# Trip schedule of the per-batch output-projection products in the first phase of a fused linear-attention and FFN kernel

A Trainium2 kernel in Tile, reviewed for correctness before it was run.

## The reference

~~~python
import numpy as np
import jax
import jax.numpy as jnp
def _softmax(x, axis=-1):
    return jax.nn.softmax(x, axis=axis)
def _gelu(x):
    return jax.nn.gelu(x, approximate=True)
def _silu(x):
    return jax.nn.silu(x)
def _sigmoid(x):
    return jax.nn.sigmoid(x)
def _layernorm(x, axis=-1, eps=1e-05):
    m = jnp.mean(x, axis=axis, keepdims=True)
    v = jnp.var(x, axis=axis, keepdims=True)
    return (x - m) / jnp.sqrt(v + eps)
def _scatter_add(tgt, idx, src, axis=0):
    return tgt.at[idx].add(src)
def _segment_sum(src, seg, n):
    return jax.ops.segment_sum(src, seg, n)
kernel_name = 'mk_seq_postln_d1_jaxref_r2_f7d420'
def setup_inputs(seed: int=0):
    np.random.seed(seed)
    _w = jnp.asarray
    def _L0_attn_setup():
        import jax, jax.numpy as jnp
        import numpy as np
        DIM = 512
        NUM_HEAD = 16
        DIM_HEAD = DIM // NUM_HEAD
        RMS_EPS = 1.1920929e-07
        EPS_LIN = 1e-06
        THETA = 10000.0
        def rmsnorm(x, g, eps=RMS_EPS):
            return x * jax.lax.rsqrt(jnp.mean(x * x, axis=-1, keepdims=True) + eps) * g
        def rope_cos_sin(seq_len, dim_head, dtype=jnp.float32):
            inv_freq = 1.0 / THETA ** (jnp.arange(0, dim_head, 2, dtype=dtype) / dim_head)
            t = jnp.arange(seq_len, dtype=dtype)
            freqs = jnp.outer(t, inv_freq)
            return (jnp.cos(freqs), jnp.sin(freqs))
        def apply_rope(t, cos, sin):
            tr = t[..., 0::2]
            ti = t[..., 1::2]
            out_r = tr * cos - ti * sin
            out_i = tr * sin + ti * cos
            return jnp.stack([out_r, out_i], axis=-1).reshape(t.shape)
        key = jax.random.key(seed)
        ks = jax.random.split(key, 5)
        B, L = (4, 2048)
        x = jax.random.normal(ks[0], (B, L, DIM), dtype=jnp.float32)
        Wqkv = jax.random.normal(ks[1], (3 * DIM, DIM), dtype=jnp.float32) * 0.02
        bqkv = jax.random.normal(ks[2], (3 * DIM,), dtype=jnp.float32) * 0.02
        gq = jnp.ones((DIM,), dtype=jnp.float32)
        gk = jnp.ones((DIM,), dtype=jnp.float32)
        Wout = jax.random.normal(ks[3], (DIM, DIM), dtype=jnp.float32) * 0.02
        bout = jax.random.normal(ks[4], (DIM,), dtype=jnp.float32) * 0.02
        gout = jnp.ones((DIM,), dtype=jnp.float32)
        return {'x': x, 'Wqkv': Wqkv, 'bqkv': bqkv, 'gq': gq, 'gk': gk, 'Wout': Wout, 'bout': bout, 'gout': gout}
    _L0_attn_in = _L0_attn_setup()
    def _L0_ffn_setup():
        import jax, jax.numpy as jnp
        import numpy as np
        DIM = 512
        def _reference_tuple_inner(x, W_r, W_k, W_v, mu_r, mu_k):
            B, T, C = x.shape
            x_prev = jnp.concatenate([jnp.zeros((B, 1, C), x.dtype), x[:, :-1, :]], axis=1)
            xr = mu_r * x + (1.0 - mu_r) * x_prev
            xk = mu_k * x + (1.0 - mu_k) * x_prev
            r = jax.nn.sigmoid(jnp.einsum('btc,dc->btd', xr, W_r))
            k = jnp.einsum('btc,dc->btd', xk, W_k)
            k_act = jnp.square(jax.nn.relu(k))
            out = r * jnp.einsum('btc,dc->btd', k_act, W_v)
            new_state = x[:, -1, :]
            return (out, new_state)
        key = jax.random.key(seed)
        ks = jax.random.split(key, 6)
        B, T, C = (8, 1024, DIM)
        x = jax.random.normal(ks[0], (B, T, C), dtype=jnp.float32)
        s = 1.0 / np.sqrt(C)
        W_r = jax.random.uniform(ks[1], (C, C), jnp.float32, -s, s)
        W_k = jax.random.uniform(ks[2], (C, C), jnp.float32, -s, s)
        W_v = jax.random.uniform(ks[3], (C, C), jnp.float32, -s, s)
        mu_r = jax.random.uniform(ks[4], (C,), jnp.float32)
        mu_k = jax.random.uniform(ks[5], (C,), jnp.float32)
        return {'x': x, 'W_r': W_r, 'W_k': W_k, 'W_v': W_v, 'mu_r': mu_r, 'mu_k': mu_k}
    _L0_ffn_in = _L0_ffn_setup()
    _d = {'L0_attn_x': _L0_attn_in['x'], 'L0_attn_Wqkv': _L0_attn_in['Wqkv'], 'L0_attn_bqkv': _L0_attn_in['bqkv'], 'L0_attn_gq': _L0_attn_in['gq'], 'L0_attn_gk': _L0_attn_in['gk'], 'L0_attn_Wout': _L0_attn_in['Wout'], 'L0_attn_bout': _L0_attn_in['bout'], 'L0_attn_gout': _L0_attn_in['gout'], 'L0_ffn_W_r': _L0_ffn_in['W_r'], 'L0_ffn_W_k': _L0_ffn_in['W_k'], 'L0_ffn_W_v': _L0_ffn_in['W_v'], 'L0_ffn_mu_r': _L0_ffn_in['mu_r'], 'L0_ffn_mu_k': _L0_ffn_in['mu_k']}
    _x0 = _d['L0_attn_x']
    _d['L0_attn_x'] = jax.random.normal(jax.random.fold_in(jax.random.key(seed), 1), (16, 1024, 512), dtype=_x0.dtype)
    del _x0
    return _d
def reference(L0_attn_x, L0_attn_Wqkv, L0_attn_bqkv, L0_attn_gq, L0_attn_gk, L0_attn_Wout, L0_attn_bout, L0_attn_gout, L0_ffn_W_r, L0_ffn_W_k, L0_ffn_W_v, L0_ffn_mu_r, L0_ffn_mu_k):
    def _L0_attn_ref(x, Wqkv, bqkv, gq, gk, Wout, bout, gout):
        import jax, jax.numpy as jnp
        import numpy as np
        DIM = 512
        NUM_HEAD = 16
        DIM_HEAD = DIM // NUM_HEAD
        RMS_EPS = 1.1920929e-07
        EPS_LIN = 1e-06
        THETA = 10000.0
        def rmsnorm(x, g, eps=RMS_EPS):
            return x * jax.lax.rsqrt(jnp.mean(x * x, axis=-1, keepdims=True) + eps) * g
        def rope_cos_sin(seq_len, dim_head, dtype=jnp.float32):
            inv_freq = 1.0 / THETA ** (jnp.arange(0, dim_head, 2, dtype=dtype) / dim_head)
            t = jnp.arange(seq_len, dtype=dtype)
            freqs = jnp.outer(t, inv_freq)
            return (jnp.cos(freqs), jnp.sin(freqs))
        def apply_rope(t, cos, sin):
            tr = t[..., 0::2]
            ti = t[..., 1::2]
            out_r = tr * cos - ti * sin
            out_i = tr * sin + ti * cos
            return jnp.stack([out_r, out_i], axis=-1).reshape(t.shape)
        B, L, D = x.shape
        qkv = x @ Wqkv.T + bqkv
        q, k, v = jnp.split(qkv, 3, axis=-1)
        q = rmsnorm(q, gq)
        k = rmsnorm(k, gk)
        split = lambda t: t.reshape(B, L, NUM_HEAD, DIM_HEAD).transpose(0, 2, 1, 3)
        q, k, v = (split(q), split(k), split(v))
        cos, sin = rope_cos_sin(L, DIM_HEAD)
        cos = cos[None, None]
        sin = sin[None, None]
        q = apply_rope(q, cos, sin)
        k = apply_rope(k, cos, sin)
        qf = jax.nn.relu(q)
        kf = jax.nn.relu(k)
        vpad = jnp.concatenate([v, jnp.ones_like(v[..., :1])], axis=-1)
        vk = jnp.einsum('bhlp,bhld->bhpd', vpad, kf)
        res = jnp.einsum('bhpd,bhld->bhlp', vk, qf)
        attn = res[..., :-1] / (res[..., -1:] + EPS_LIN)
        attn = attn.transpose(0, 2, 1, 3).reshape(B, L, D)
        out = rmsnorm(attn @ Wout.T + bout, gout)
        return out
    def _L0_ffn_ref(x, W_r, W_k, W_v, mu_r, mu_k):
        import jax, jax.numpy as jnp
        import numpy as np
        DIM = 512
        def _reference_tuple_inner(x, W_r, W_k, W_v, mu_r, mu_k):
            B, T, C = x.shape
            x_prev = jnp.concatenate([jnp.zeros((B, 1, C), x.dtype), x[:, :-1, :]], axis=1)
            xr = mu_r * x + (1.0 - mu_r) * x_prev
            xk = mu_k * x + (1.0 - mu_k) * x_prev
            r = jax.nn.sigmoid(jnp.einsum('btc,dc->btd', xr, W_r))
            k = jnp.einsum('btc,dc->btd', xk, W_k)
            k_act = jnp.square(jax.nn.relu(k))
            out = r * jnp.einsum('btc,dc->btd', k_act, W_v)
            new_state = x[:, -1, :]
            return (out, new_state)
        return _reference_tuple_inner(x, W_r, W_k, W_v, mu_r, mu_k)[0]
    x = L0_attn_x
    x = _layernorm(x + _L0_attn_ref(x, L0_attn_Wqkv, L0_attn_bqkv, L0_attn_gq, L0_attn_gk, L0_attn_Wout, L0_attn_bout, L0_attn_gout), axis=-1)
    x = _layernorm(x + _L0_ffn_ref(x, L0_ffn_W_r, L0_ffn_W_k, L0_ffn_W_v, L0_ffn_mu_r, L0_ffn_mu_k), axis=-1)
    return x
_drawn_inputs = setup_inputs
def setup_inputs(seed=0):
    import zlib
    import numpy as np
    out = dict(_drawn_inputs(seed))
    spreads = {'L0_attn_gq': (1.0, 0.6), 'L0_attn_gk': (1.0, 0.6), 'L0_attn_gout': (1.0, 0.2)}
    factors = {'L0_ffn_mu_r': 7.822}
    for name, (base, spread) in spreads.items():
        noise = np.random.default_rng([zlib.crc32(name.encode()), seed]).standard_normal(out[name].shape)
        drawn = base * np.exp(spread * noise) if base else spread * noise
        out[name] = jnp.asarray(drawn.astype(out[name].dtype))
    for name, factor in factors.items():
        out[name] = (out[name] * factor).astype(out[name].dtype)
    return out
~~~

## The kernel before

This version produced NaN or inf:

~~~text
NonfiniteError: m_d14_11183 has 131072 nan elements, 100%
~~~

~~~python
from contextlib import ExitStack
import concourse.bass as bass
import concourse.tile as tile
from concourse import mybir
from concourse.masks import make_identity
from concourse._compat import with_exitstack
F32 = mybir.dt.float32
F32R = mybir.dt.float32r
BF16 = mybir.dt.bfloat16
AF = mybir.ActivationFunctionType
ALU = mybir.AluOpType
AX = mybir.AxisListType
P = 128
DIM = 512
NC_ = DIM // P
HEADS = 16
DH = 32
HH = DH // 2
VW = 2 * P + 2
HT = 512
NT = HT // P
RMS_EPS = 1.1920929e-07
EPS_LIN = 1e-06
LN_EPS = 1e-05
@with_exitstack
def kernel_body(
    ctx: ExitStack,
    tc: tile.TileContext,
    x: bass.AP,
    xt: bass.AP,
    wqkv: bass.AP,
    bqkv: bass.AP,
    gqk: bass.AP,
    wout: bass.AP,
    bout: bass.AP,
    gout: bass.AP,
    wr: bass.AP,
    wk: bass.AP,
    wv: bass.AP,
    mu_r: bass.AP,
    mu_k: bass.AP,
    cos_t: bass.AP,
    sin_t: bass.AP,
    out: bass.AP,
):
    nc = tc.nc
    V, S, G, T = nc.vector, nc.scalar, nc.gpsimd, nc.tensor
    N = x.shape[0]
    NB = N // 8
    NH = N // NT
    const = ctx.enter_context(tc.tile_pool(name="const", bufs=1))
    dram = ctx.enter_context(tc.tile_pool(name="dram", bufs=1, space=bass.MemoryType.DRAM))
    def f32(ap):
        return ap.bitcast(F32)
    q_d, m_d, ks_d = {}, {}, {}
    ident = const.tile([P, P], F32, name="ident")
    make_identity(nc, ident)
    rstd_all = const.tile([P, N, 2], F32, name="rstd_all")
    mhalf = const.tile([P, 2], F32, name="mhalf")
    V.memset(mhalf, -0.5)
    def rsqrt(dst, src):
        G.tensor_tensor(dst, src, mhalf[:, 0 : src.shape[1]], ALU.pow)
    w_f = {}
    for n in "krv":
        for h in "hl":
            w_f[n, h] = const.tile([P, NC_, DIM], F32R, name=f"w_{n}{h}")
    with ExitStack() as a_ctx:
        ca = a_ctx.enter_context(tc.tile_pool(name="consta", bufs=1))
        wa = a_ctx.enter_context(tc.tile_pool(name="worka", bufs=1))
        pa = a_ctx.enter_context(tc.tile_pool(name="psuma", bufs=1, space=bass.MemoryType.PSUM))
        xts, xh, xl = {}, {}, {}
        def load_xt(i):
            xts[i] = wa.tile([P, NC_, P], F32, tag="xt", bufs=2, name=f"xt{i}")
            nc.sync.dma_start(out=xts[i], in_=xt[i])
        def split_x(i):
            xh[i] = wa.tile([P, NC_, P], F32R, tag="xh", bufs=3, name=f"xh{i}")
            xl[i] = wa.tile([P, NC_, P], F32R, tag="xl", bufs=3, name=f"xl{i}")
            S.copy(xh[i], xts[i])
            V.tensor_sub(xl[i], xts[i], f32(xh[i]))
            xts.pop(i)
        load_xt(0)
        w_qkv = {h: ca.tile([P, NC_, 3 * DIM], F32R, name=f"wqkv_{h}") for h in "hl"}
        w_o = {h: ca.tile([P, NC_, DIM], F32R, name=f"wout_{h}") for h in "hl"}
        def split_w(dst, src, c, cols, lo, dma):
            w = wa.tile([P, DIM], F32, tag="wstage", bufs=2, name="wstage")
            dma.dma_start(out=w, in_=src[:, c, cols])
            S.copy(dst["h"][:, c, cols], w)
            lo.tensor_sub(dst["l"][:, c, cols], w, f32(dst["h"][:, c, cols]))
        split_x(0)
        for c in range(NC_):
            split_w(w_qkv, wqkv, c, slice(0, DIM), V, nc.sync)
            split_w(w_qkv, wqkv, c, slice(DIM, 2 * DIM), G, nc.scalar)
        for c in range(NC_):
            split_w(w_qkv, wqkv, c, slice(2 * DIM, 3 * DIM), (V, G)[c % 2], nc.scalar)
        load_xt(1)
        split_x(1)
        load_xt(2)
        b_qk = ca.tile([P, 2 * DIM], F32, name="b_qk")
        nc.scalar.dma_start(out=b_qk, in_=bqkv[0 : 2 * DIM].partition_broadcast(P))
        g_qk = ca.tile([P, 2 * DIM], F32, name="g_qk")
        nc.scalar.dma_start(out=g_qk, in_=gqk.partition_broadcast(P))
        cos = ca.tile([P, 8, HH], F32, name="cos")
        nc.scalar.dma_start(out=cos, in_=cos_t)
        sin = ca.tile([P, 8, HH], F32, name="sin")
        nc.scalar.dma_start(out=sin, in_=sin_t)
        bvm = ca.tile([P, NC_, P], F32, name="bvm")
        nc.scalar.dma_start(
            out=bvm.rearrange("p g n -> p (g n)"),
            in_=bqkv[2 * DIM : 3 * DIM].partition_broadcast(P),
        )
        mask = ca.tile([P, P], F32, name="mask")
        V.memset(mask, 0.0)
        for h in range(P // DH):
            V.memset(mask[h * DH : (h + 1) * DH, h * DH : (h + 1) * DH], 1.0)
        for g in range(NC_):
            V.tensor_mul(bvm[:, g, :], bvm[:, g, :], mask)
        state = {}
        ps_kv = {}
        def bank_a(name):
            return pa.tile([P, DIM], F32, tag="mm", bufs=4, name=name)
        def proj(i, j):
            ps = bank_a(f"ps{'qkv'[j]}{i}")
            cols = slice(j * DIM, (j + 1) * DIM)
            for c in range(NC_):
                for n, (a, b) in enumerate(((xh, "h"), (xh, "l"), (xl, "h"))):
                    T.matmul(
                        ps,
                        lhsT=a[i][:, c, :],
                        rhs=w_qkv[b][:, c, cols],
                        start=(c == 0 and n == 0),
                        stop=(c == NC_ - 1 and n == 2),
                    )
            return ps
        qks = {}
        def norm(i, ps):
            qk = wa.tile([P, 2 * DIM], F32, tag="qk", bufs=2, name=f"qk{i}")
            ss = wa.tile([P, 2], F32, tag="ss", bufs=3, name=f"ss{i}")
            junk = wa.tile([P, DIM], BF16, tag="junk", name=f"junk{i}")
            for j in range(2):
                cols = slice(j * DIM, (j + 1) * DIM)
                V.tensor_add(qk[:, cols], ps[j], b_qk[:, cols])
                S.activation(junk, qk[:, cols], AF.Square, accum_out=ss[:, j : j + 1])
            V.tensor_scalar(ss, ss, 1.0 / DIM, RMS_EPS, ALU.mult, ALU.add)
            rsqrt(rstd_all[:, i, :], ss)
            G.tensor_mul(qk, qk, g_qk)
            qks[i] = qk
        def rope(i):
            qk = qks.pop(i)
            t1 = wa.tile([P, 2 * DIM], F32, tag="t1", bufs=1, name=f"t1{i}")
            t2 = wa.tile([P, 2 * DIM], F32, tag="t2", bufs=1, name=f"t2{i}")
            ro = wa.tile([P, 2 * DIM], F32, tag="ro", bufs=2, name=f"ro{i}")
            def rows(tl):
                return tl.rearrange("p (h i) -> p h i", i=HH)
            def halves(tl):
                return tl.rearrange("p (h two i) -> p h two i", two=2, i=HH)
            def table(tb):
                return tb[:, i % 8, :].unsqueeze(1).to_broadcast([P, 4 * HEADS, HH])
            V.tensor_mul(rows(t1), rows(qk), table(cos))
            V.tensor_mul(rows(t2), rows(qk), table(sin))
            a1, a2, o = halves(t1), halves(t2), halves(ro)
            V.tensor_sub(o[:, :, 0, :], a1[:, :, 0, :], a2[:, :, 1, :])
            V.tensor_add(o[:, :, 1, :], a2[:, :, 0, :], a1[:, :, 1, :])
            q_d[i] = dram.tile([P, DIM], F32, name=f"q_d{i}")
            nc.sync.dma_start(out=q_d[i], in_=ro[:, 0:DIM])
            kh = wa.tile([P, DIM], F32R, tag="kh", bufs=3, name=f"kh{i}")
            kl = wa.tile([P, DIM], F32R, tag="kl", bufs=3, name=f"kl{i}")
            S.activation(kh, ro[:, DIM : 2 * DIM], AF.Relu)
            V.scalar_tensor_tensor(
                kl, ro[:, DIM : 2 * DIM], 0.0, f32(kh), ALU.max, ALU.subtract
            )
            return kh, kl
        def scale_v(i, ps):
            v = wa.tile([P, NC_, VW], F32R, tag="v", bufs=3, name=f"v{i}")
            rs = rstd_all[:, i, 1:2]
            pv = ps.rearrange("p (g n) -> p g n", g=NC_)
            vh, vl = v[:, :, 0:P], v[:, :, P + 2 : VW]
            S.activation(vh, pv, AF.Copy, scale=rs)
            V.scalar_tensor_tensor(vl, pv, rs, f32(vh), ALU.mult, ALU.subtract)
            rb = rs.unsqueeze(1).to_broadcast([P, NC_, 1])
            V.tensor_copy(v[:, :, P : P + 1], rb)
            V.tensor_sub(v[:, :, P + 1 : P + 2], rb, f32(v[:, :, P : P + 1]))
            return v
        def add_kv(i):
            kh, kl, v = state.pop(i)
            b, t = i // 8, i % 8
            if t == 0:
                ps_kv[b] = pa.tile([P, NC_, DIM], F32, tag="kv", bufs=1, name=f"pskv{b}")
            for g in range(NC_):
                cols = slice(g * P, (g + 1) * P)
                T.matmul(
                    ps_kv[b][:, g, 0:VW],
                    lhsT=kh[:, cols],
                    rhs=v[:, g, :],
                    start=(t == 0),
                    stop=False,
                    skip_group_check=True,
                )
                T.matmul(
                    ps_kv[b][:, g, 0 : P + 2],
                    lhsT=kl[:, cols],
                    rhs=v[:, g, 0 : P + 2],
                    start=False,
                    stop=(t == 7),
                    skip_group_check=True,
                )
        fin = {}
        def finish_a(b):
            ps = ps_kv.pop(b)
            kc = wa.tile([P, NC_], F32, tag="kc", name=f"kc{b}")
            V.reduce_sum(kc, ps[:, :, P : P + 2], AX.X)
            kv = wa.tile([P, NC_, P], F32, tag="kv", name=f"kv{b}")
            S.copy(kv, ps[:, :, P + 2 : VW])
            V.tensor_add(kv, kv, ps[:, :, 0:P])
            V.tensor_mul(kv, kv, mask.unsqueeze(1).to_broadcast([P, NC_, P]))
            ks_d[b] = dram.tile([NC_, P], F32, name=f"ks_d{b}")
            with nc.allow_non_contiguous_dma(reason="512 numbers"):
                nc.sync.dma_start(out=ks_d[b].rearrange("g p -> p g"), in_=kc)
            for g in range(NC_):
                V.scalar_tensor_tensor(
                    kv[:, g, :], bvm[:, g, :], kc[:, g : g + 1], kv[:, g, :], ALU.mult, ALU.add
                )
            fin[b] = kv
        def finish_b(b):
            kv = fin.pop(b)
            ps_t = bank_a(f"pskvt{b}").rearrange("p (g n) -> p g n", g=NC_)
            for g in range(NC_):
                T.transpose(ps_t[:, g, :], kv[:, g, :], ident)
            th = wa.tile([P, NC_, P], F32R, tag="kvth", name=f"kvth{b}")
            tl = wa.tile([P, NC_, P], F32R, tag="kvtl", name=f"kvtl{b}")
            S.copy(th, ps_t)
            V.tensor_sub(tl, ps_t, f32(th))
            fin[b] = th, tl
        def finish_c(b, g):
            th, tl = fin[b]
            if g == 0:
                m_d[b] = dram.tile([P, 2, NC_, DIM], F32, name=f"m_d{b}")
            ps = bank_a(f"psm{b}{g}")
            for n, (a, r) in enumerate(((th, "h"), (th, "l"), (tl, "h"))):
                T.matmul(ps, lhsT=a[:, g, :], rhs=w_o[r][:, g, :], start=(n == 0), stop=(n == 2))
            m = wa.tile([P, 2, DIM], F32R, tag="m", bufs=1, name=f"m{b}{g}")
            S.copy(m[:, 0, :], ps)
            V.tensor_sub(m[:, 1, :], ps, f32(m[:, 0, :]))
            nc.sync.dma_start(out=m_d[b][:, :, g, :], in_=f32(m))
        late = [(w_o, wout, c) for c in range(NC_)]
        for n, w in (("k", wk), ("r", wr), ("v", wv)):
            late += [({h: w_f[n, h] for h in "hl"}, w, c) for c in range(NC_)]
        v_s, k_s = {}, {}
        for i in range(N + 4):
            if i + 3 < N:
                load_xt(i + 3)
            b, t = divmod(i - 3, 8)
            if i < N:
                norm(i, [proj(i, 0), proj(i, 1)])
            if i + 2 < N:
                split_x(i + 2)
            if i - 3 >= 0 and t == 7:
                finish_a(b)
            if i < N:
                pv = proj(i, 2)
            if 0 <= i - 2 < N:
                add_kv(i - 2)
            if i - 4 >= 0 and (i - 4) % 8 == 7:
                finish_b((i - 4) // 8)
            if i - 13 >= 0 and (i - 13) % 8 < NC_ and i < N:
                finish_c((i - 13) // 8, (i - 13) % 8)
            if i == N + 3:
                for g in range(NC_):
                    finish_c(NB - 1, g)
            if 0 <= i - 1 < N:
                k_s[i - 1] = rope(i - 1)
            if i < N:
                v_s[i] = scale_v(i, pv)
            if 0 <= i - 1 < N:
                state[i - 1] = *k_s.pop(i - 1), v_s.pop(i - 1)
            if 1 <= i and late and i < N:
                d, w, c = late.pop(0)
                split_w(d, w, c, slice(0, DIM), G, nc.sync)
    cb = ctx.enter_context(tc.tile_pool(name="constb", reuse_waits="tile", bufs=1))
    wb = ctx.enter_context(tc.tile_pool(name="workb", reuse_waits="tile", bufs=1))
    pb = ctx.enter_context(tc.tile_pool(name="psumb", reuse_waits="tile", bufs=1, space=bass.MemoryType.PSUM))
    b_out = cb.tile([P, DIM], F32, name="b_out")
    nc.scalar.dma_start(out=b_out, in_=bout.partition_broadcast(P))
    g_out = cb.tile([P, DIM], F32, name="g_out")
    nc.scalar.dma_start(out=g_out, in_=gout.partition_broadcast(P))
    mu, omm = {}, {}
    for n, m in (("k", mu_k), ("r", mu_r)):
        mu[n] = cb.tile([P, NC_], F32, name=f"mu_{n}")
        nc.scalar.dma_start(out=mu[n], in_=m)
        omm[n] = cb.tile([P, NC_], F32, name=f"omm_{n}")
        V.tensor_scalar(omm[n], mu[n], -1.0, 1.0, ALU.mult, ALU.add)
    halo = cb.tile([P, NC_], F32, name="halo")
    xs, qs, qT, ms, ksb = {}, {}, {}, {}, {}
    def bank(name):
        return pb.tile([P, DIM], F32, tag="mm", bufs=5, name=name)
    def small(w, tag, name):
        return wb.tile([P, w], F32, tag=tag, bufs=4, name=name)
    def load_m(b, c):
        ms[b, c] = wb.tile([P, 2, DIM], F32R, tag="m", bufs=6, name=f"mb{b}{c}")
        nc.sync.dma_start(out=f32(ms[b, c]), in_=m_d[b][:, :, c, :])
        if c == 0:
            ksb[b] = wb.tile([P, DIM], F32, tag="ks", bufs=2, name=f"ksb{b}")
            nc.sync.dma_start(
                out=ksb[b], in_=ks_d[b].rearrange("g p -> (g p)").partition_broadcast(P)
            )
    def load_q(j):
        qs[j] = wb.tile([P, DIM], F32, tag="q", bufs=3, name=f"q{j}")
        nc.sync.dma_start(out=qs[j], in_=q_d[j])
    def load_x(j):
        xs[j] = wb.tile([P, DIM], F32, tag="x", bufs=11, name=f"x{j}")
        nc.sync.dma_start(out=xs[j], in_=x[j])
    def heads(tl):
        return tl.rearrange("p (h d) -> p h d", d=DH)
    def part_q(j):
        q = qs[j]
        pr = wb.tile([P, DIM], F32, tag="y", bufs=2, name=f"pr{j}")
        V.scalar_tensor_tensor(pr, q, 0.0, ksb[j // 8], ALU.max, ALU.mult)
        den = small(HEADS, "den", f"den{j}")
        V.reduce_sum(den, heads(pr), AX.X)
        rs = rstd_all[:, j, 0:1]
        V.tensor_scalar(den, den, rs, EPS_LIN, ALU.mult, ALU.add)
        V.reciprocal(den, den)
        V.tensor_scalar(den, den, rs, None, ALU.mult)
        V.scalar_tensor_tensor(
            heads(q), heads(q), 0.0, den.unsqueeze(2).to_broadcast([P, HEADS, DH]), ALU.max, ALU.mult
        )
    def part_qt(j):
        q = qs.pop(j)
        ps = pb.tile([P, NC_, P], F32, tag="qt", bufs=1, name=f"psqt{j}")
        for c in range(NC_):
            T.transpose(ps[:, c, :], q[:, c * P : (c + 1) * P], ident)
        th = wb.tile([P, NC_, P], F32R, tag="qth", bufs=2, name=f"qth{j}")
        tl = wb.tile([P, NC_, P], F32R, tag="qtl", bufs=2, name=f"qtl{j}")
        S.copy(th, ps)
        V.tensor_sub(tl, ps, f32(th))
        qT[j] = th, tl
    def product(ps, pairs, rows, cols):
        n = len(pairs)
        for c, (a, b) in enumerate(pairs):
            for k, (u, w) in enumerate(((0, 0), (0, 1), (1, 0))):
                T.matmul(
                    ps,
                    lhsT=a[u][:, rows],
                    rhs=b[w][:, cols],
                    start=(c == 0 and k == 0),
                    stop=(c == n - 1 and k == 2),
                )
    every = slice(0, DIM)
    def part_m(j):
        th, tl = qT.pop(j)
        ps = bank(f"psy{j}")
        m = [ms[j // 8, c] for c in range(NC_)]
        product(
            ps,
            [((th[:, c, :], tl[:, c, :]), (m[c][:, 0, :], m[c][:, 1, :])) for c in range(NC_)],
            slice(0, P),
            every,
        )
        return ps
    def layernorm(xt, sm, name):
        nm = small(1, "nm", f"nm{name}")
        V.tensor_scalar(nm, sm, -1.0 / DIM, None, ALU.mult)
        sq = small(1, "sq", f"sq{name}")
        junk = wb.tile([P, DIM], BF16, tag="junk", name=f"junk{name}")
        S.activation(junk, xt, AF.Square, bias=nm, accum_out=sq)
        V.tensor_scalar(sq, sq, 1.0 / DIM, LN_EPS, ALU.mult, ALU.add)
        rs = small(1, "rs", f"rs{name}")
        rsqrt(rs, sq)
        V.tensor_mul(nm, nm, rs)
        S.activation(xt, xt, AF.Identity, scale=rs, bias=nm)
    def part_y(j, ps):
        y = wb.tile([P, DIM], F32, tag="y", bufs=2, name=f"y{j}")
        V.tensor_add(y, ps, b_out)
        ss = small(1, "sq", f"yss{j}")
        junk = wb.tile([P, DIM], BF16, tag="junk", name=f"yjunk{j}")
        S.activation(junk, y, AF.Square, accum_out=ss)
        V.tensor_scalar(ss, ss, 1.0 / DIM, RMS_EPS, ALU.mult, ALU.add)
        rs = small(1, "rs", f"yrs{j}")
        rsqrt(rs, ss)
        G.tensor_mul(y, y, g_out)
        sm = small(1, "sm", f"ysm{j}")
        V.scalar_tensor_tensor(xs[j], y, rs, xs[j], ALU.mult, ALU.add, accum_out=sm)
        layernorm(xs[j], sm, f"a{j}")
    mix = {}
    def part_t(s, c):
        ps = pb.tile([P, HT], F32, tag="t", bufs=2, name=f"pst{s}{c}")
        for t in range(NT):
            T.transpose(
                ps[:, t * P : (t + 1) * P], xs[NT * s + t][:, c * P : (c + 1) * P], ident
            )
        for n in "kr":
            m = wb.tile([P, HT], F32, tag="mix", bufs=3, name=f"mix{n}{s}{c}")
            S.activation(m, ps, AF.Copy, scale=mu[n][:, c : c + 1])
            V.scalar_tensor_tensor(
                m[:, 1:HT], ps[:, 0 : HT - 1], omm[n][:, c : c + 1], m[:, 1:HT], ALU.mult, ALU.add
            )
            if s % 2 == 1:
                V.scalar_tensor_tensor(
                    m[:, 0:1], halo[:, c : c + 1], omm[n][:, c : c + 1], m[:, 0:1], ALU.mult, ALU.add
                )
            bufs = {"k": 5, "r": 6}[n]
            mh = wb.tile([P, HT], F32R, tag=f"m{n}h", bufs=bufs, name=f"m{n}h{s}{c}")
            ml = wb.tile([P, HT], F32R, tag=f"m{n}l", bufs=bufs, name=f"m{n}l{s}{c}")
            S.copy(mh, m)
            G.tensor_sub(ml, m, f32(mh))
            mix[s, n, c] = mh, ml
        if s % 2 == 0:
            V.tensor_copy(halo[:, c : c + 1], ps[:, HT - 1 : HT])
    kact, gate = {}, {}
    def w_pair(n, c):
        return w_f[n, "h"][:, c, :], w_f[n, "l"][:, c, :]
    def part_fk(s, o):
        ps = bank(f"psk{s}{o}")
        product(
            ps,
            [(w_pair("k", c), mix[s, "k", c]) for c in range(NC_)],
            slice(o * P, (o + 1) * P),
            every,
        )
        r = wb.tile([P, HT], F32, tag="r", bufs=2, name=f"r{s}{o}")
        S.activation(r, ps, AF.Relu)
        kh = wb.tile([P, HT], F32R, tag="kah", bufs=5, name=f"kah{s}{o}")
        kl = wb.tile([P, HT], F32R, tag="kal", bufs=5, name=f"kal{s}{o}")
        S.activation(kh, r, AF.Square)
        S.activation(r, r, AF.Square)
        G.tensor_sub(kl, r, f32(kh))
        kact[s, o] = kh, kl
    def part_fr(s, t):
        ps = bank(f"psr{s}{t}")
        product(
            ps,
            [(mix[s, "r", c], w_pair("r", c)) for c in range(NC_)],
            slice(t * P, (t + 1) * P),
            every,
        )
        gate[s, t] = wb.tile([P, DIM], F32, tag="gate", bufs=4, name=f"gate{s}{t}")
        S.activation(gate[s, t], ps, AF.Sigmoid)
    def part_fv(s, t):
        j = NT * s + t
        ps = bank(f"psv{s}{t}")
        product(
            ps,
            [(kact[s, o], w_pair("v", o)) for o in range(NC_)],
            slice(t * P, (t + 1) * P),
            every,
        )
        z = gate.pop((s, t))
        V.tensor_mul(z, z, ps)
        sm = small(1, "sm", f"zsm{j}")
        V.scalar_tensor_tensor(xs[j], z, 1.0, xs[j], ALU.mult, ALU.add, accum_out=sm)
        layernorm(xs[j], sm, f"f{j}")
        nc.sync.dma_start(out=out[j], in_=xs[j])
    ffn = (
        (("k", 0), ("k", 1), ("k", 2)),
        (("k", 3), ("t", 0), ("r", 0), ("r", 1)),
        (("t", 1), ("r", 2), ("r", 3), ("t", 2), ("v", 0)),
        (("t", 3), ("v", 1), ("v", 2), ("v", 3)),
    )
    for c in range(NC_):
        load_m(0, c)
    load_q(0)
    load_q(1)
    load_x(0)
    for s in range(-2, NH):
        for u in range(NT):
            j = NT * (s + 2) + u
            if j + 2 < N:
                load_q(j + 2)
            if j + 1 < N:
                load_x(j + 1)
            if j == 0:
                part_q(0)
                part_qt(0)
            if j + 1 < N:
                part_q(j + 1)
            for what, n in ffn[u]:
                if what == "t":
                    if 0 <= s + 1 < NH:
                        part_t(s + 1, n)
                elif s >= 0:
                    {"k": part_fk, "r": part_fr, "v": part_fv}[what](s, n)
            if j < N:
                ps = part_m(j)
                if j + 1 < N:
                    part_qt(j + 1)
                part_y(j, ps)
                if j % 8 in (6, 7) and j // 8 + 1 < NB:
                    for c in (0, 1) if j % 8 == 6 else (2, 3):
                        load_m(j // 8 + 1, c)
def kernel(
    L0_attn_x,
    L0_attn_Wqkv,
    L0_attn_bqkv,
    L0_attn_gq,
    L0_attn_gk,
    L0_attn_Wout,
    L0_attn_bout,
    L0_attn_gout,
    L0_ffn_W_r,
    L0_ffn_W_k,
    L0_ffn_W_v,
    L0_ffn_mu_r,
    L0_ffn_mu_k,
):
    import numpy as np
    import concourse.bacc as bacc
    from concourse.bass_utils import run_bass_kernel_spmd
    x = np.asarray(L0_attn_x)
    length = x.shape[1]
    inv_freq = (
        np.float32(1.0)
        / np.power(np.float64(10000.0), np.arange(0, DH, 2) / DH).astype(np.float32)
    ).astype(np.float32)
    freqs = np.outer(np.arange(length, dtype=np.float32), inv_freq).astype(np.float32)
    freqs = freqs.reshape(length // P, P, HH).transpose(1, 0, 2)
    perm = np.arange(DIM).reshape(HEADS, HH, 2).transpose(0, 2, 1).reshape(DIM)
    qkv = np.concatenate([perm, DIM + perm, 2 * DIM + np.arange(DIM)])
    def chunks(w):
        return np.asarray(w).T.reshape(NC_, P, -1).transpose(1, 0, 2)
    xt = x.reshape(-1, P, NC_, P).transpose(0, 3, 2, 1)
    given = {
        "x": x.reshape(-1, P, DIM),
        "xt": xt,
        "wqkv": chunks(np.asarray(L0_attn_Wqkv)[qkv]),
        "bqkv": np.asarray(L0_attn_bqkv)[qkv],
        "gqk": np.concatenate([np.asarray(L0_attn_gq)[perm], np.asarray(L0_attn_gk)[perm]]),
        "wout": chunks(L0_attn_Wout),
        "bout": L0_attn_bout,
        "gout": L0_attn_gout,
        "wr": chunks(L0_ffn_W_r),
        "wk": chunks(L0_ffn_W_k),
        "wv": chunks(L0_ffn_W_v),
        "mu_r": np.asarray(L0_ffn_mu_r).reshape(NC_, P).T,
        "mu_k": np.asarray(L0_ffn_mu_k).reshape(NC_, P).T,
        "cos_t": np.cos(freqs.astype(np.float64)).astype(np.float32),
        "sin_t": np.sin(freqs.astype(np.float64)).astype(np.float32),
    }
    nc = bacc.Bacc("TRN2", target_bir_lowering=False, num_devices=1)
    arrays, args = {}, []
    for name, a in given.items():
        a = np.ascontiguousarray(a)
        arrays[f"in_{name}_dram"] = a
        args.append(
            nc.dram_tensor(
                f"in_{name}_dram", a.shape, mybir.dt.from_np(a.dtype), kind="ExternalInput"
            ).ap()
        )
    args.append(
        nc.dram_tensor("out_0_dram", given["x"].shape, F32, kind="ExternalOutput").ap()
    )
    with tile.TileContext(nc) as tc:
        kernel_body(tc, *args)
    r = run_bass_kernel_spmd(nc, [arrays], core_ids=[0])
    return r.results[0]["out_0_dram"].reshape(x.shape)
~~~

## The change

The first phase builds, for each batch of eight token tiles, a key-value matrix, transposes it, multiplies it by the output weights in four chunks and stores the chunks in `m_d[b]` for the second phase. The change issues each batch's four `finish_c` chunks one trip sooner, starting on the trip right after `finish_b`. All four chunks of every batch but the last then fall inside the main trips (`i < N`), and the last batch is still flushed at `i == N + 3`.

~~~diff
--- before.py
+++ after.py
@@ -260,10 +260,10 @@
             if 0 <= i - 2 < N:
                 add_kv(i - 2)
             if i - 4 >= 0 and (i - 4) % 8 == 7:
                 finish_b((i - 4) // 8)
-            if i - 13 >= 0 and (i - 13) % 8 < NC_ and i < N:
-                finish_c((i - 13) // 8, (i - 13) % 8)
+            if i - 12 >= 0 and (i - 12) % 8 < NC_ and i < N:
+                finish_c((i - 12) // 8, (i - 12) % 8)
             if i == N + 3:
                 for g in range(NC_):
                     finish_c(NB - 1, g)
             if 0 <= i - 1 < N:
~~~

## The check

The check is the build for the chip, then a run in the instruction-level simulator with its race detector on. The run must end, and the outputs must be finite and agree with the reference within bounds. The ways it can end:

A. it passes
B. a data race: two accesses to the same memory (SBUF, PSUM or DRAM) that nothing orders, a PSUM bank conflict among them
C. a semaphore race: a wait that different increments can meet, or an increment or clear that is not ordered with a wait and can change what the wait sees
D. deadlock or hang: instructions wait on each other for ever, whether the build finds the cycle, the simulator stops, or the run times out
E. NaN or inf turns up in an output or on the way
F. wrong values: finite, but they differ from the reference by more than the check allows
G. a read of memory that was never written or still holds another tile's data, or an access out of bounds
H. the build refuses the kernel: no space, an operand or instruction that the hardware rules do not allow, or a check of the builder such as low-precision accumulation
I. the chip stops the program with an error

## The review, before the run

**Coverage of `m_d` (the earlier NaN).** N = 16·1024/128 = 128 and NB = 16. Before the change, chunk g of batch b ran at i = 8b+13+g under `i < N`. For b = 14 that gives 125, 126, 127 and 128, so chunk 3 was dropped.

The reported 131072 elements are 128·2·512, exactly one read of `m_d[b][:, :, c, :]`. Now chunk g runs at i = 8b+12+g. For b = 14 that is 124 to 127, all below 128. Batches 0 to 13 end earlier. Batch 15 would start at i = 132, outside the loop, and is covered by `if i == N + 3`. Every (b, g) is written exactly once. `m_d[b]` is created at g == 0, which still comes first.

**Order of producers.** `add_kv(8b+7)` runs at i = 8b+9, `finish_a(b)` at 8b+10, `finish_b(b)` at 8b+11 and the first `finish_c` at 8b+12. `fin[b]` therefore already holds `(th, tl)`, not `kv`. For b = 15 the trips are 129, 130 and 131, and at 131 `finish_b` stands above the flush in the code. This is the place closest to the edge: one more trip earlier would unpack the wrong value.

**`kvth`/`kvtl`, one slot each.** They are written at 8b+11 and last read at 8b+15, then written again at 8b+19. For the last pair, the reads end at 127 and the write is at 131. Safe.

**`w_o`.** Its four chunks are the first entries of `late`, popped at i = 1 to 4. The first use is now i = 12. Safe.

**PSUM.** `bank_a` has four banks and `ps_kv` takes the other four, eight in all. A trip with `finish_c` first writes psq, psk, psv, psm in code order. That pattern already existed on other trips, and trip 8b+11 has the same four with `pskvt`. psq and psk are released by `norm`, psv by `scale_v`, and psm by the copy and subtract into `m`. Nothing in `finish_c` waits for later work of its own trip, so no slot cycle appears. At i = 131 five tiles pass through four banks, each evacuated directly.

**`m`, one slot.** The next `S.copy(m[:, 0, :], ps)` must wait for the previous store. Access tracking supplies that order, and the spacing of one chunk per trip is unchanged.

**Accumulation in `ps_kv`.** Each g owns a 2 KiB bank. Only the first kh matmul at t == 0 has start, and it covers all `VW` = 258 columns before kl adds to 130 of them. This agrees with the zero-region rule in the Trainium skill, page "PSUM — Partial Sum Buffer". `finish_a(b)` precedes the next batch's first `add_kv` within trip 8b+10.

**Second phase.** `load_m(14, 3)` is issued at j = 111 and reuses a slot of batch 13, so the earlier run had gone that far without another reported fault. The remaining trips, j = 112 to 127 and s = 30, 31, repeat the same pattern with guards on j and `s + 1 < NH`. The `x` tag has 11 slots, and trip u = 2 wants a twelfth tile before `out` of the oldest is sent. The load has to be scheduled after that store, as in the steady state already run. `ms` with 6 slots and `ksb` with 2 fit the split loads at j%8 = 6 and 7.

**Layout and numerics.** The head permutation is shared by q, k, gains and biases, and v is unpermuted. Key rstd enters through v and its ones column, and query rstd through `den`. The value bias is added as `bvm * kc`. The halo is used only for odd s, matching 1024-token sequences. The denominators sum nonnegative terms. Each product keeps hi·hi, hi·lo and lo·hi, so only the small lo·lo term is lost.

**Least trust.** The pools with `reuse_waits="tile"` take over first-phase memory while its tail (`finish_b`, `finish_c` of batch 15) still runs. The change leaves that tail as it was. The final values have not been seen, since the earlier run stopped before producing all outputs.

Chances: A 0.90, B 0.025, C 0.005, D 0.015, E 0.01, F 0.03, G 0.005, H 0.005, I 0.005.

Forecast: A

## The result

The version passed the check.

## Why

The run with the offset 13 shown above decides what was wrong, and the pass decides that moving the offset was enough.

**Every chunk of `m_d` is written.** N is 16·1024/128 = 128, so NB is 16.

- With `i - 13`, chunk g of batch b falls on trip 8b + 13 + g. Batch 14 gets trips 125, 126, 127 and 128, and `i < N` refuses the last one. That makes 14·4 + 3 + 4 = 63 calls of `finish_c` for 64 chunks.
- The tool named `m_d14` with `131072 nan elements, 100%`. That is 128·2·512, one load of `m_d[b][:, :, c, :]`, which matches the missing chunk 3.
- With `i - 12`, batch 14 gets trips 124 to 127. Batch 15 would begin at 132, past the last trip 131, so only the flush at `if i == N + 3:` writes it. All 64 chunks are written once.

Trip 127 is the last that the guard admits, so there is no slack on the late side.

**The producer stays ahead.** `finish_b(b)` runs on trip 8b + 11 and sets `fin[b] = th, tl`. The first `finish_c` is now on trip 8b + 12. The flush of batch 15 has no trip to spare on the early side: it shares trip 131 with `finish_b(15)`, and on trip 130 `fin[15]` is still `kv` (not run). The chunks in the main trips have one trip to spare: with `i - 11`, `finish_c` would share the trip with `finish_b`, which stands above it in the loop (not run). With `i - 10` it would meet `fin[b] = kv` from `finish_a`, and `th, tl = fin[b]` would unpack the wrong object (not run).

**`kvth` and `kvtl`.** Each tag has one slot. It is written on trip 8b + 11, read through 8b + 15, and written again on 8b + 19. For the last two batches the reads end on trip 127 and the next write is on 131.

**`w_o`.** Its four chunks are the first entries of `late`, taken on trips 1 to 4. The first use moves from trip 13 to trip 12.

**PSUM banks.** `bank_a` has four slots and `ps_kv` covers the other four banks. Trip 8b + 12 now allocates psq, psk, psv and psm. Trip 8b + 11 already allocated four with `pskvt`. Each is emptied by work that waits for nothing later in its trip.

**`m`.** There is one slot, and the copy into `m[:, 0, :]` waits for the store of the previous chunk. In the main trips one chunk per trip is unchanged, and no tile size changes, so the space that the earlier build found still suffices.

**Second phase.** In the twelve-tile spots of tag `x` (11 slots), `load_x` needs the slot that a later `part_fv` frees. That store depends on no later load, so the wait ends. The pass shows that this tail also completes.

**Not settled.** The result gives no error margin, so the numerical distance from the bounds is unknown. Nothing shows how `reuse_waits="tile"` orders the second-phase pools against batch 15's tail. The pass says that no race was reported there and that the outputs agreed within the bounds.

## On a chip

The simulator pass leaves open how close the chip's activation results come to the reference: the Trainium skill, page "ScalarE: Activation LUTs", says these functions are piecewise fits with an error budget per function, and `AF.Sigmoid` forms the gate here. Nothing shown tells whether the simulator reproduces those fits or the chip's treatment of the float32r operands, and no chip run is shown.

## The review in hindsight

The forecast was right. The deciding step was the trip count under "Coverage of `m_d`": it put the old chunk 3 of batch 14 on trip 128, matched the tool's 131072 elements to one chunk load, and showed the new trips 124 to 127 with batch 15 left whole for the flush.

One claim is easy to read too widely. Under "Order of producers" the review says "one more trip earlier would unpack the wrong value". Read with the sentence before it, as a claim about the flush of batch 15, it is right: on trip 130 `fin[15]` is still `kv`. It does not carry over to the chunks in the main trips. On trip 8b + 11 `finish_b` stands above `finish_c`, so `fin[b]` would already hold `(th, tl)`. There the wrong object appears only two trips earlier. For those chunks the tighter edge is the late one, where chunk 3 of batch 14 sits on trip 127. The forecast did not depend on this.

A smaller omission: the review names trip u = 2 as wanting a twelfth `x` tile. Trip u = 3 wants one too: tile 4s + 12 is loaded while 4s + 1 is still held. The same argument closes it.

## What to carry to other kernels

When work is staggered over loop trips and a guard cuts the tail, write out the trip of the last chunk of the last two groups and compare it with the guard and with the final flush. Here one trip of offset was the difference between a chunk never written and a complete buffer. Compare the element count in a nonfinite report with the shape of each load, since it can identify the missing piece. For the early limit of such a shift, use both the trip numbers and the order of calls inside one trip.
